# A change to a kernel

A Trainium2 kernel in raw Bass. Each change is traced through the code before it is run; then its result is given, and at the end why.

## The inputs

From the reference program:

~~~python
kernel_name = 'mk_gnn_ffn_d1_gnn_r32_7e50d7'
~~~

The reference program's inputs, by name, type and shape:

~~~text
x: float32 [3125, 256]
src: int32 [50000]
dst: int32 [50000]
L0_gnn_conv_weight: float32 [256, 256]
L0_gnn_conv_bias: float32 [256]
L0_gnn_self_weight: float32 [256, 256]
L0_gnn_bias: float32 [256]
L0_gnn_gamma: float32 [256]
L0_gnn_beta: float32 [256]
L0_ffn_gate_w: float32 [256, 8]
L0_ffn_gate_b: float32 [8]
L0_ffn_w1: float32 [8, 256, 1024]
L0_ffn_b1: float32 [8, 1024]
L0_ffn_w2: float32 [8, 1024, 256]
L0_ffn_b2: float32 [8, 256]
~~~

## The kernel

This version passes the check below. Parts that the changes do not touch are left out, as marked.

~~~python
from contextlib import ExitStack
from math import ceil
import concourse.bass as bass
from concourse import mybir
ALU = mybir.AluOpType
ACT = mybir.ActivationFunctionType
AX_X = mybir.AxisListType.X
F32 = mybir.dt.float32
F32R = mybir.dt.float32r
BF16 = mybir.dt.bfloat16
I32 = mybir.dt.int32
NT = 25
MARGIN = 4
BATCH = 8
DPG = 2
TB = 3
XG = 5
EPS = 1e-5
ROUND = 12582912.0
NOWHERE = 1.0e6
FLT_MAX = 3.4028234663852886e38
CAPACITY_FACTOR = 1.25
INFINITE = 1.0e4
LG = 4
T_BANKS = (5, 6, 7)
TURN = 3
E_BANKS = (4, 1)
L_BANKS = (2, 3)
def gnn_then_moe(nc, x, src, dst, conv_w, conv_b, self_w, self_b, gamma, beta,
                 gate_w, gate_b, w1, b1, w2, b2, out):
    N, D = x.shape
    E = src.shape[0]
    NX, _, F = w1.shape
    NP = N // NT
    NCH = E // NP
    CPT = NCH // NT
    WIN = CPT + 2 * MARGIN
    RING = 2 * CPT
    NB = WIN // BATCH
    KD = D // 128
    KF = F // 128
    CAP = max(1, ceil(CAPACITY_FACTOR * N / NX))
    SLOTS = 512
    SP4 = ceil(CAP / 4)
    SC = 4 * SP4
    TOK, PRB, RES = D, D + 1, D + 4
    ROW = RES + D
    GRP = 100
    NG = NCH // GRP
    HALVES = ((0, KD * F), (KD * F, KD * F + KF * D))
    BN_POOL = (1, 2, 3)
    ROUTES = ((0, 3 * LG), (3 * LG, NT))
    NQ = ceil(NT / LG)
    TX = NT // XG
    DC = NCH // (XG * DPG)
    NDEG = XG * DPG
    def owner(t):
        if t // TX == XG - 1:
            return "dve"
        return "pool" if t // TX >= 1 and t % TX >= 2 else "act"
    def h2_count(who, tiles):
        return sum(owner(t) == who for t in range(tiles))
    assert NT * NP == N and NCH * NP == E and CPT * NT == NCH and SC <= SLOTS
    assert WIN % BATCH == 0 and MARGIN * 2 == BATCH and NT % 2 == 1 and NX % 2 == 0
    table = nc.dram_tensor("message_table", (N, D), F32).ap()
    slots = nc.dram_tensor("dispatched_rows", (NX * SLOTS, ROW), F32).ap()
    with ExitStack() as ctx:
        def sb(name, shape, dt=F32):
            return ctx.enter_context(nc.sbuf_tensor(name, shape, dt))
        def sem(name):
            return ctx.enter_context(nc.semaphore(name))
        FB = 4
# ... lines 73 to 77 left out
        class Part:
            def __init__(self, start, size):
                self.at, self.end = arena_at + start, arena_at + start + size
            def place(self, name, shape, dt=F32):
                size = 2 if dt == BF16 else 4
                for n in shape[1:]:
                    size *= n
                t = nc.alloc_sbuf_tensor_at(name, shape, dt, offset=self.at)
                self.at += ceil(size / 32) * 32
                assert self.at <= self.end, name
                return t
        starts = [0, part_a, part_a + part_b, part_a + part_b + part_c, part_a + part_b + part_c + part_d,
                  part_a + part_b + part_c + part_d + part_e]
        def part(n):
            return Part(starts[n], (part_a, part_b, part_c, part_d, part_e, part_f)[n])
        XY = part(0).place("XY", [NP, NT, ROW])
        Y = XY[:, :, 0:D]
        X = XY[:, :, RES:ROW]
        Z = part(1).place("Z", [NP, NT, D])
        G = part(2).place("G", [NP, RING, D])
        OH = part(3).place("OH", [NP, WIN, NP])
# ... lines 99 to 109 left out
        p = part(2)
        lgT = p.place("lgT", [NX, 2, LG * NP])
        t8a = p.place("t8a", [NP, NT, NX])
        t8b = p.place("t8b", [NP, NT, NX])
        raw = part(5).place("raw", [128, KD * F + KF * D])
        w_hi, w_lo = [], []
# ... lines 116 to 122 left out
        R = p.place("R", [SP4, 2, 4, D])
# ... lines 124 to 132 left out
        def w1_of(a):
            return a[:, 0:KD * F].rearrange("p (k f) -> p k f", k=KD)
        def w2_of(a):
            return a[:, KD * F:].rearrange("p (k d) -> p k d", k=KF)
        empty = sb("empty", [SP4, 1, ROW])
        ident = sb("ident", [128, 128])
# ... lines 139 to 163 left out
        std = sb("std", [NP, NT])
        rstd = sb("rstd", [NP, NT])
        nmr = sb("nmr", [NP, NT])
        rstd1 = sb("rstd1", [NP, NT])
        sqdeg = sb("sqdeg", [NT, NP])
# ... lines 169 to 175 left out
        bnr = sb("bnr", [NP, 4, D])
        lg = sb("lg", [NP, NT, NX])
        pick = sb("pick", [NP, NT, NX], BF16)
        v25 = sb("v25", [NP, 5, NT])
        slot_i = sb("slot_i", [NP, NT], I32)
        tok_i = sb("tok_i", [SP4, 2, 4], I32)
        PS = ctx.enter_context(nc.psum_tensor("PS", [128, 8, 512], F32))
# ... lines 183 to 215 left out
        out_init = sem("out_init")
        var2_ready, std2_ready, nmr_ready, h2_turned, h2T_ready = (
            sem(s) for s in ("var2_ready", "std2_ready", "nmr_ready", "h2_turned", "h2T_ready"))
        h2_ready = {who: sem(f"h2_ready_{who}") for who in ("act", "pool", "dve")}
        logits_done, logits_copied, logits_turned = (
            sem(s) for s in ("logits_done", "logits_copied", "logits_turned"))
        shifted, exped, picked, counted, slots_ready, probs_ready, scattered = (
            sem(s) for s in ("shifted", "exped", "picked", "counted", "slots_ready", "probs_ready", "scattered"))
        raw_ld = [sem(f"raw_ld{half}") for half in range(2)]
        w_hi_ready, w_lo_ready = sem("w_hi_ready"), sem("w_lo_ready")
# ... lines 226 to 232 left out
        NCONST = 10
        block = ctx.enter_context(nc.Block())
        def one(n):
            return bass.ds(n, 1)
        def hold(eng, s, n):
            eng.wait_ge(s, n)
            eng.sem_inc(passed, 1)
        def past(n):
            return n + 1
        def free(g, k):
            return TX * g + max(0, k - 1)
        @block.sync
        def _(sp):
            def edge_list(a):
                return a.rearrange("(k p j) -> p k j", k=NG, j=NP)
            sp.dma_start(erow[:, 0], edge_list(dst)).then_inc(dst_ld, 16)
            xt = x.rearrange("(t p) d -> p t d", p=NP)
# ... lines 250 to 253 left out
            def weights(e, first=False):
                sources = (w1[one(e)].rearrange("a (k p) f -> p (a k) f", p=128),
                           w2[one(e)].rearrange("a (k p) d -> p (a k) d", p=128))
                for half, (place, source) in enumerate(zip((w1_of(raw), w2_of(raw)), sources)):
                    if not first:
                        sp.wait_ge(w_hi_ready, 2 * e - 1 + half)
                        sp.wait_ge(w_lo_ready, 2 * e - 1 + half)
                    sp.dma_start(place, source).then_inc(raw_ld[half], 16)
            def load_rows(e, b):
                sp.dma_start(R[:, b], slots[bass.ds(e * SLOTS, SC), 0:D]
                             .rearrange("(p j) c -> p j c", j=4)).then_inc(r_ld[b], 16)
            def load_tail(e, b):
                sp.dma_start(tail[:, b], slots[bass.ds(e * SLOTS, SC), D:ROW]
                             .rearrange("(p j) c -> p j c", j=4)).then_inc(tail_ld[b], 16)
            weights(0, True)
            sp.wait_ge(consts, NCONST)
            for e in range(NX):
                sp.dma_start(slots[e * SLOTS:e * SLOTS + SC, :].rearrange("(p j) c -> p j c", j=4),
                             empty[:].to_broadcast([SP4, 4, ROW])).then_inc(empties_stored, 16)
            tt = table.rearrange("(t p) d -> p t d", p=NP)
            for g in range(XG):
# ... lines 275 to 287 left out
            sp.wait_ge(out_init, 16 * XG)
            sp.dma_start(b2row[:], b2.rearrange("(a e) d -> a e d", a=1).to_broadcast([SP4, NX, D])).then_inc(b2_ld, 16)
            def inputs(e, b):
                sp.wait_ge(r_turned, e - 1)
                load_rows(e, b)
                weights(e)
            def tokens(e, i, b):
                sp.wait_ge(y_ready, e - 1)
                load_tail(e, b)
                sp.wait_ge(placed[b], 64 * i)
                sp.sem_inc(yb_free, 1)
# ... lines 299 to 310 left out
        def _(pool):
# ... lines 312 to 344 left out
            pool.tensor_tensor(Y[:, a:z, :], Y[:, a:z, :],
                               dinv[:, a:z].unsqueeze(2).to_broadcast([NP, TX, D]), ALU.mult).then_inc(y_scaled[4], 1)
            pool.wait_ge(table_stored, 16 * XG)
            def gather_half(half, i):
# ... lines 349 to 385 left out
            for n, g in enumerate(BN_POOL):
                piece = Z[:, g * TX:(g + 1) * TX, :]
                pool.tensor_tensor(piece, piece, bnr[:, 2].unsqueeze(1).to_broadcast([NP, TX, D]),
                                   ALU.mult).then_inc(pool_step, 1)
                pool.wait_ge(pool_step, 4 + n)
                pool.tensor_tensor(piece, piece, bnr[:, 3].unsqueeze(1).to_broadcast([NP, TX, D]),
                                   ALU.add).then_inc(bn_part, 1)
            for t in range(NT):
                if owner(t) == "pool":
                    pool.wait_ge(nmr_ready, 2 + t // TX + 1)
                    pool.tensor_scalar(Y[:, t, :], X[:, t, :], rstd[:, t:t + 1], nmr[:, t:t + 1],
                                       ALU.mult, ALU.add).then_inc(h2_ready["pool"], 1)
            for n, (t0, t1) in enumerate(ROUTES):
                pool.wait_ge(slots_ready, n + 1)
                pool.wait_ge(probs_ready, n + 1)
                for who in h2_ready:
                    if h2_count(who, t1) > 0:
                        pool.wait_ge(h2_ready[who], h2_count(who, t1))
                for t in range(t0, t1):
                    if t == 0:
                        pool.wait_ge(empties_stored, 16 * NX)
                    pool.indirect_dma_start(
                        out=slots, out_offset=bass.IndirectOffsetOnAxis(ap=slot_i[:, t:t + 1], axis=0),
                        in_=XY[:, t, :], in_offset=None,
                        bounds_check=NX * SLOTS - 1, oob_is_err=False).then_inc(scattered, 16)
            pool.wait_ge(scattered, 16 * NT)
            pool.wait_ge(out_init, 16 * XG)
            def low_parts(e, b):
                for half, (a, z) in enumerate(HALVES):
                    hold(pool, w_hi_ready, 2 * e + half + 1)
                    pool.tensor_tensor(w_lo[b][:, a:z], raw[:, a:z], w_hi[b][:, a:z].bitcast(F32),
                                       ALU.subtract).then_inc(w_lo_ready, 1)
            def place_rows(e, b):
                hold(pool, y_ready, e + 1)
                for j in range(4):
                    pool.indirect_dma_start(
                        out=out, out_offset=bass.IndirectOffsetOnAxis(ap=tok_i[:, b, j:j + 1], axis=0),
                        in_=yb[:, b, j, :], in_offset=None,
                        bounds_check=N - 1, oob_is_err=False).then_inc(placed[b], 16)
# ... lines 425 to 432 left out
        def _(act):
# ... lines 434 to 436 left out
            for c, v in enumerate((conv_b, self_b, gamma, beta)):
                act.dma_start(rows[:, c], v.rearrange("(a d) -> a d", a=1).to_broadcast([NP, D])).then_inc(rows_ld, 16)
            act.dma_start(wg[:], gate_w.rearrange("(k p) e -> p k e", p=128)).then_inc(gate_ld, 16)
            act.dma_start(gb[:], gate_b.rearrange("(e a) -> e a", a=1)).then_inc(gate_ld, 16)
# ... lines 441 to 448 left out
            def copy_hT(g, k):
                act.wait_ge(h_turned, past(TX * g + k + 1))
                act.wait_ge(xw_done, past(free(g, k)))
                act.activation(hT[:, k % 2], PS[:, 3 + k % 2, 0:KD * NP].rearrange("p (k n) -> p k n", k=KD),
                               ACT.Copy).then_inc(hT_ready, 1)
            def copy_xw(g, k):
                act.wait_ge(xw_done, past(TX * g + k + 1))
                act.activation(Y[:, one(TX * g + k), :].rearrange("p a d -> p (a d)"), PS[0:NP, 5 + k % 2, 0:D],
                               ACT.Copy).then_inc(xw_copied, 1)
# ... lines 458 to 463 left out
            def layernorm(g, first, k):
                act.wait_ge(h_turned, past(TX * (g - 1) + k + 1))
                t = one(first + k)
                act.activation(h5[:, k], X[:, t, :].rearrange("p a d -> p (a d)"), ACT.Identity, bias=nmr[:, t],
                               scale=rstd[:, t]).then_inc(h_ready, 1)
            act.wait_ge(nmr_ready, 1)
            for k in range(TX):
                layernorm(XG, 0, k)
# ... lines 472 to 481 left out
            def stage(i, half, first=False):
                if not first:
                    for s in range(half * CPT, (half + 1) * CPT):
                        act.wait_ge(gathered[s], 16 * i)
                act.activation(idx[:, half * CPT:(half + 1) * CPT],
                               srcT[:, bass.ds(RING * i + half * CPT, CPT)], ACT.Copy).then_inc(idx_staged, 1)
            stage(0, 0, True)
            stage(0, 1, True)
            def copy_self(g, first, k):
                act.wait_ge(xw_done, past(TX * g + k + 1))
                act.activation(Z[:, one(first + k), :].rearrange("p a d -> p (a d)"), PS[0:NP, 5 + k % 2, 0:D],
                               ACT.Copy).then_inc(xw_copied, 1)
            def second_lap(g, first, last=False):
                for k in range(TX):
                    copy_hT(g, k)
                    if k >= 1:
                        copy_self(g, first, k - 1)
                    if not last:
                        layernorm(g + 1, first + TX, k)
                copy_self(g, first, TX - 1)
            with act.Fori(XG, 2 * XG - 1) as g:
                second_lap(g, TX * (g - XG))
            second_lap(2 * XG - 1, NT - TX, last=True)
            def high_parts(e, b):
                for half, (a, z) in enumerate(HALVES):
                    act.wait_ge(raw_ld[half], 16 * (e + 1))
                    act.activation(w_hi[b][:, a:z], raw[:, a:z], ACT.Copy).then_inc(w_hi_ready, 1)
            def square(t, b, done):
                act.wait_ge(dev_ready, t + 1)
                act.activation(dev[:, b, 1], dev[:, b, 0], ACT.Square).then_inc(done, 1)
            def two_squares(i):
                stage(i, 0)
                square(2 * i - 2, 0, squared)
                stage(i, 1)
                square(2 * i - 1, 1, squared)
            two_squares(1)
            act.wait_ge(missed, 1)
            high_parts(0, 0)
            with act.Fori(2, NT // 2) as i:
                two_squares(i)
            stage(NT // 2, 0)
            square(NT - 3, 0, squared)
            square(NT - 2, 1, squared)
            square(NT - 1, 0, squared)
            act.wait_ge(flag_ready, 1)
            late = act.value_load(flag[0:1, 0:1], min_val=0, max_val=E)
            with act.If(late > 0):
                with act.Fori(0, NT) as t:
                    act.wait_ge(fx_dev, t + 1)
                    act.activation(dev[:, 0, 1], dev[:, 0, 0], ACT.Square).then_inc(fx_squared, 1)
            act.wait_ge(bn_scale, 1)
            act.activation(bnr[:, 1], bnr[:, 0], ACT.Sqrt, bias=eps[0:NP, 0:1]).then_inc(bnstd, 1)
            act.wait_ge(gate_ld, 32)
            def copy_h2T(t):
                act.wait_ge(h2_turned, t + 1)
                if t >= TB:
                    act.wait_ge(logits_done, t - TB + 1)
                act.activation(hT[:, t % TB], PS[:, T_BANKS[t % TB], 0:KD * NP].rearrange("p (k n) -> p k n", k=KD),
                               ACT.Copy).then_inc(h2T_ready, 1)
            def copy_logits(q):
                n = min(LG, NT - LG * q)
                act.wait_ge(logits_done, LG * q + n)
                if q >= 2:
                    act.wait_ge(logits_turned, q - 1)
                act.activation(lgT[:, q % 2, 0:n * NP], PS[0:NX, E_BANKS[q % 2], 0:n * NP], ACT.Identity,
                               bias=gb[:]).then_inc(logits_copied, 1)
            def copy_tile(t):
                copy_h2T(t)
                if t % LG == AFTER - 1 and t >= LG:
                    copy_logits(t // LG - 1)
            AFTER = 2
            for g in range(XG):
                act.wait_ge(var2_ready, g + 1)
                act.activation(std[:, g * TX:(g + 1) * TX], mv[:, g * TX:(g + 1) * TX, 1], ACT.Sqrt,
                               bias=eps[0:NP, 0:1]).then_inc(std2_ready, 1)
                if g >= 1:
                    for t in range((g - 1) * TX, g * TX):
                        copy_tile(t)
                if g < XG - 1:
                    act.wait_ge(nmr_ready, 2 + g + 1)
                for t in range(g * TX, (g + 1) * TX):
                    if owner(t) == "act":
                        act.activation(Y[:, t, :], X[:, t, :], ACT.Identity, bias=nmr[:, t:t + 1],
                                       scale=rstd[:, t:t + 1]).then_inc(h2_ready["act"], 1)
            def exp_part(n):
                t0, t1 = ROUTES[n]
                act.wait_ge(shifted, n + 1)
                act.activation(t8b[:, t0:t1], t8a[:, t0:t1], ACT.Exp).then_inc(exped, 1)
            for t in range((XG - 1) * TX, NT):
                copy_tile(t)
                if t == NT - 1 - TURN:
                    exp_part(0)
            for q in range(NQ - 2, NQ):
                copy_logits(q)
            exp_part(1)
            act.wait_ge(b1_ready, 1)
            def high_rows(e):
                act.wait_ge(r_turned, e + 1)
                act.activation(buf_hi[:], PS[:, 0:KD, 0:SC], ACT.Copy).then_inc(buf_hi_ready, 1)
            def hidden(e):
                for f in range(KF):
                    act.wait_ge(hid_done, KF * e + f + 1)
                    act.wait_ge(hid_lo_ready, past(KF * e + f - 1) if f >= 2 else past(KF * e))
                    act.activation(hid[:, f % 2], PS[:, 2 + f % 2, 0:SC], ACT.Relu,
                                   bias=b1c[:, one(KF * e + f)]).then_inc(hid_relu, 1)
                    act.wait_ge(hid_relu, KF * e + f + 1)
                    act.wait_ge(ffn_done, past(e))
                    act.activation(hid_hi[:, f], hid[:, f % 2], ACT.Copy).then_inc(hid_hi_ready, 1)
            high_rows(0)
            act.wait_ge(scattered, 16 * NT)
            act.wait_ge(out_init, 16 * XG)
            hidden(0)
            high_parts(1, 1)
            high_rows(1)
            with act.Fori(1, NX // 2) as i:
                for b in range(2):
                    hidden(2 * i - 1 + b)
                    high_rows(2 * i + b)
                    high_parts(2 * i + b, b)
            hidden(NX - 1)
        @block.tensor
        def _(pe):
            for s in (h_turned, xw_done, ffn_done):
                pe.sem_inc(s, 1)
            pe.sem_inc(deg_counted, DPG)
            pe.wait_ge(ident_ready, 1)
            idn = ident[0:NP, 0:NP]
            def turn_edges(which):
                pe.wait_ge(erow_conv, which + 1)
                for k in range(NG):
                    mm = pe.transpose(PS[0:NP, which, k * GRP:(k + 1) * GRP], erow_f[:, which, k],
                                      ident[0:GRP, 0:GRP])
                mm.then_inc(erow_turned, 1)
            turn_edges(0)
            def turn_h(g, k):
                pe.wait_ge(h_ready, TX * g + k + 1)
                pe.wait_ge(hT_ready, past(free(g, k)))
                for c in range(KD):
                    mm = pe.transpose(PS[:, 3 + k % 2, c * NP:(c + 1) * NP], h5[:, k, c * 128:(c + 1) * 128], idn)
                mm.then_inc(h_turned, 1)
            def times_w(g, k, which):
                pe.wait_ge(hT_ready, past(TX * g + k + 1))
                pe.wait_ge(xw_copied, past(free(g, k)))
                for c in range(KD):
                    mm = pe.matmul(PS[0:NP, 5 + k % 2, 0:D], hT[:, k % 2, c], wcs[:, c, which * D:(which + 1) * D],
                                   start=(c == 0), stop=(c == KD - 1))
                mm.then_inc(xw_done, 1)
            def count(g, b):
                pe.wait_ge(onehot_deg, DPG * g + b + 1)
                for k in range(DC):
                    mm = pe.matmul(PS[0:NT, 2, 0:NP], onq[:, b, :, k], onr[:, b, :, k],
                                   start=False, stop=False, skip_group_check=True)
                mm.then_inc(deg_counted, 1)
# ... lines 635 to 672 left out
            def sum_dev(t, b, ready, stop=False):
                pe.wait_ge(ready, t + 1)
                for c in range(2):
                    mm = pe.matmul(PS[0:NP, 2 + c, 0:D], ones[:], dev[:, b, c], start=False, stop=stop,
                                   skip_group_check=True)
                return mm
            def zero_sums():
                for c in range(2):
                    pe.matmul(PS[0:NP, 2 + c, 0:D], nought[:], rows[:, 0], start=True, stop=False,
                              skip_group_check=True)
# ... lines 683 to 688 left out
            def two_tiles(i):
                aggregate(2 * i, 0, -MARGIN, 0, WIN, i)
                sum_dev(2 * i - 2, 0, squared).then_inc(dev_summed, 1)
                aggregate(2 * i + 1, 1, half, 0, WIN, i)
                sum_dev(2 * i - 1, 1, squared).then_inc(dev_summed, 1)
            two_tiles(1)
            pe.wait_ge(missed, 1)
            pe.matmul(PS[0:1, 7, 0:1], ones[:, 0:1], missing[:], start=True, stop=True).then_inc(missed_sum, 1)
            with pe.Fori(2, NT // 2) as i:
                two_tiles(i)
            aggregate(NT - 1, 0, -MARGIN, 0, CPT + MARGIN, NT // 2)
            sum_dev(NT - 3, 0, squared).then_inc(dev_summed, 1)
            sum_dev(NT - 2, 1, squared).then_inc(dev_summed, 1)
            sum_dev(NT - 1, 0, squared, stop=True).then_inc(dev_summed, 1)
            pe.wait_ge(flag_ready, 1)
            late = pe.value_load(flag[0:1, 0:1], min_val=0, max_val=E)
            with pe.If(late > 0):
                with pe.Fori(0, NCH) as c:
                    with pe.Fori(0, NT) as t:
                        pe.wait_ge(fx_gathered, 16 * (c + 1))
                        pe.wait_ge(fx_onehot, NT * c + t + 1)
                        pe.matmul(PS[0:NP, 4, 0:D], OH[:, 0], G[:, 0, :], start=True, stop=True).then_inc(fx_mm, 1)
                zero_sums()
                with pe.Fori(0, NT) as t:
                    sum_dev(t, 0, fx_squared).then_inc(fx_summed, 1)
            pe.wait_ge(gate_ld, 32)
            def turn_h2(t):
                pe.wait_ge(h2_ready[owner(t)], h2_count(owner(t), t + 1))
                if t >= TB:
                    pe.wait_ge(h2T_ready, t - TB + 1)
                for k in range(KD):
                    mm = pe.transpose(PS[:, T_BANKS[t % TB], k * NP:(k + 1) * NP], Y[:, t, k * 128:(k + 1) * 128], idn)
                mm.then_inc(h2_turned, 1)
            def logits(t):
                q, n = t // LG, t % LG
                pe.wait_ge(h2T_ready, t + 1)
                if n == 0 and q >= 2:
                    pe.wait_ge(logits_copied, q - 1)
                for k in range(KD):
                    mm = pe.matmul(PS[0:NX, E_BANKS[q % 2], n * NP:(n + 1) * NP], wg[:, k], hT[:, t % TB, k],
                                   start=(k == 0), stop=(k == KD - 1))
                mm.then_inc(logits_done, 1)
            def turn_logits(q):
                pe.wait_ge(logits_copied, q + 1)
                for t in range(LG * q, min(NT, LG * (q + 1))):
                    mm = pe.transpose(PS[0:NP, L_BANKS[t >= ROUTES[1][0]], t * NX:(t + 1) * NX],
                                      lgT[:, q % 2, (t % LG) * NP:(t % LG + 1) * NP], ident[0:NX, 0:NX])
                mm.then_inc(logits_turned, 1)
            def count_tokens(n):
                t0, t1 = ROUTES[n]
                pe.wait_ge(picked, n + 1)
                counts = PS[0:NP, 0, 0:NT * NX].rearrange("p (t e) -> p t e", e=NX)
                pe.matmul(counts[:, t0:t1], upper[:], pick[:, t0:t1], start=True, stop=False, skip_group_check=True)
                for t in range(t1 - 1):
                    a = max(t + 1, t0)
                    mm = pe.matmul(counts[:, a:t1], ones_bf[:], pick[:, t].unsqueeze(1).to_broadcast([NP, t1 - a, NX]),
                                   start=False, stop=(t == t1 - 2), skip_group_check=True)
                mm.then_inc(counted, 1)
            for t in range(NT):
                turn_h2(t)
                if t >= TB - 1:
                    done = t - TB + 1
                    logits(done)
                    if done % LG == 2 and done >= LG:
                        turn_logits(done // LG - 1)
                if t == NT - 1 - TURN:
                    count_tokens(0)
            for t in range(NT - TB + 1, NT):
                logits(t)
            for q in range(NQ - 2, NQ):
                turn_logits(q)
            count_tokens(1)
            def turn_rows(e, i, b):
                pe.wait_ge(r_ld[b], 16 * (i + 1))
                for j in range(4):
                    for k in range(KD):
                        mm = pe.transpose(PS[:, k, j * SP4:(j + 1) * SP4], R[:, b, j, k * 128:(k + 1) * 128],
                                          ident[0:SP4, 0:SP4])
                mm.then_inc(r_turned, 1)
            def hidden(e, b):
                pe.wait_ge(buf_hi_ready, e + 1)
                pe.wait_ge(buf_lo_ready, e + 1)
                pe.wait_ge(w_hi_ready, 2 * e + 1)
                pe.wait_ge(w_lo_ready, 2 * e + 1)
                h, l = w1_of(w_hi[b]), w1_of(w_lo[b])
                for f in range(KF):
                    cols = slice(f * 128, (f + 1) * 128)
                    if f >= 2:
                        pe.wait_ge(hid_relu, KF * e + f - 1)
                    for k in range(KD):
                        pe.matmul(PS[:, 2 + f % 2, 0:SC], h[:, k, cols], buf_hi[:, k], start=(k == 0), stop=False)
                        pe.matmul(PS[:, 2 + f % 2, 0:SC], h[:, k, cols], buf_lo[:, k], start=False, stop=False)
                        mm = pe.matmul(PS[:, 2 + f % 2, 0:SC], l[:, k, cols], buf_hi[:, k],
                                       start=False, stop=(k == KD - 1))
                    mm.then_inc(hid_done, 1)
            def results(e, b):
                pe.wait_ge(w_hi_ready, 2 * e + 2)
                pe.wait_ge(w_lo_ready, 2 * e + 2)
                pe.wait_ge(y_copied, past(4 * e))
                h, l = w2_of(w_hi[b]), w2_of(w_lo[b])
                for f in range(KF):
                    pe.wait_ge(hid_lo_ready, past(KF * e + f + 1))
                    for j in range(4):
                        cols = slice(j * SP4, (j + 1) * SP4)
                        o = PS[0:SP4, 4 + j, 0:D]
                        pe.matmul(o, hid_hi[:, f, cols], h[:, f], start=(f == 0), stop=False)
                        pe.matmul(o, hid_hi[:, f, cols], l[:, f], start=False, stop=False)
                        mm = pe.matmul(o, hid_lo[:, f, cols], h[:, f], start=False, stop=(f == KF - 1))
                mm.then_inc(ffn_done, 1)
            turn_rows(0, 0, 0)
            hidden(0, 0)
            turn_rows(1, 0, 1)
            results(0, 0)
            with pe.Fori(1, NX // 2) as i:
                hidden(2 * i - 1, 1)
                turn_rows(2 * i, i, 0)
                results(2 * i - 1, 1)
                hidden(2 * i, 0)
                turn_rows(2 * i + 1, i, 1)
                results(2 * i, 0)
            hidden(NX - 1, 1)
            results(NX - 1, 1)
        @block.vector
        def _(dve):
            done = [0]
            def link(ins):
                done[0] += 1
                ins.then_inc(dve_step, 1)
                dve.wait_ge(dve_step, done[0])
            def flat(a):
                return a.rearrange("p a d -> p (a d)")
            for s in (y_copied, hid_lo_ready):
                dve.sem_inc(s, 1)
# ... lines 822 to 824 left out
            def layer_stats(g, ready):
                for t in range(g * TX, (g + 1) * TX):
                    ins = dve.bn_stats(stats[:, t], X[:, t, :])
                link(ins)
                for t in range(g * TX, (g + 1) * TX):
                    ins = dve.bn_aggr(mv[:, t], stats[:, t])
                ins.then_inc(ready, 1)
            def layer_rstd(g, root):
                dve.wait_ge(root, g + 1)
                return dve.reciprocal(rstd[:, g * TX:(g + 1) * TX], std[:, g * TX:(g + 1) * TX])
            for g in range(XG):
                dve.wait_ge(x_ld[g], 16)
                layer_stats(g, var_ready)
                if g == 0:
                    dve.wait_ge(erow_turned, 1)
                    link(dve.tensor_copy(dstT[:], PS[0:NP, 0, 0:NCH]))
                    link(dve.tensor_scalar(qf[:], dstT[:], 1.0 / NP, 0.5 / NP - 0.5, ALU.mult, ALU.add))
                    link(dve.tensor_scalar(rf[:], qf[:], ROUND, None, ALU.add))
                    link(dve.tensor_scalar(qf[:], rf[:], ROUND, None, ALU.subtract))
                    dve.tensor_copy(q_bf[:], qf[:])
                    link(dve.scalar_tensor_tensor(out=r_bf[:], in0=qf[:], scalar=-float(NP), in1=dstT[:],
                                                  op0=ALU.mult, op1=ALU.add))
                if g == 1:
                    dve.wait_ge(src_ld, 16)
# ... lines 849 to 853 left out
            dve.wait_ge(rstd_ready, NT)
            dve.scalar_tensor_tensor(out=nmr[:], in0=mv[:, :, 0], scalar=-1.0, in1=rstd[:], op0=ALU.mult,
                                     op1=ALU.mult).then_inc(nmr_ready, 1)
            dve.tensor_scalar(rstd1[:], rstd[:], 1.0, None, ALU.add).then_inc(nmr_ready, 1)
            def layernorm(g, first):
                dve.wait_ge(h_turned, past(TX * g))
                for k in range(TX):
                    dve.tensor_scalar(h5[:, k], flat(X[:, one(first + k), :]), mv[:, one(first + k), 0],
                                      rstd[:, one(first + k)], ALU.subtract, ALU.mult).then_inc(h_ready, 1)
            with dve.Fori(0, XG) as g:
                layernorm(g, TX * g)
                for b in range(DPG):
                    dve.wait_ge(deg_counted, DPG * g + b + 1)
                    c = bass.ds(DC * (DPG * g + b), DC)
                    dve.tensor_tensor(onq[:, b], q_bf[:, c].unsqueeze(1).to_broadcast([NP, NT, DC]), lanes[:, 0:NT],
                                      ALU.is_equal)
                    dve.tensor_tensor(onr[:, b], r_bf[:, c].unsqueeze(1).to_broadcast([NP, NP, DC]), lanes[:],
                                      ALU.is_equal).then_inc(onehot_deg, 1)
            dve.wait_ge(degsqrt_turned, 1)
            dve.reciprocal(dinv[:], PS[0:NP, 0, 0:NT]).then_inc(dinv_ready, 1)
            dve.wait_ge(dinv_ready, 1)
            dve.wait_ge(xw_copied, past(NT))
            for g in range(2):
                a, z = g * TX, (g + 1) * TX
                dve.tensor_tensor(Y[:, a:z, :], Y[:, a:z, :], dinv[:, a:z].unsqueeze(2).to_broadcast([NP, TX, D]),
                                  ALU.mult).then_inc(y_scaled[g], 1)
            def onehot_tile(t, par, skip, end, first=False):
                n = end - skip
                dve.tensor_scalar(dloc[:, par, skip:end], dstT[:, bass.ds(CPT * t - MARGIN + skip, n)],
                                  tile0[:, one(t)], None, ALU.subtract).then_inc(dloc_ready, 1)
                dve.wait_ge(dloc_ready, t + 1)
                for b in range(NB):
                    if not first:
                        dve.wait_ge(batch_done, NB * (t - 1) + b + 1)
                    for k in range(max(skip, b * BATCH), min(end, (b + 1) * BATCH)):
                        ins = dve.tensor_scalar(OH[:, k], lane[:], dloc[:, par, k:k + 1], None, ALU.is_equal)
                    ins.then_inc(onehots, 1)
            onehot_tile(0, 0, MARGIN, WIN, first=True)
            dve.wait_ge(nmr_ready, 2)
            dve.wait_ge(rows_ld, 64)
            link(dve.tensor_tensor(bnr[:, 0], rows[:, 0], rows[:, 1], ALU.add))
            with dve.Fori(XG, 2 * XG) as g:
                first = TX * (g - XG)
                dve.wait_ge(h_ready, TX * (g + 1))
                for k in range(TX):
                    t = one(first + k)
                    ins = dve.tensor_scalar(flat(X[:, t, :]), flat(X[:, t, :]), rstd1[:, t], nmr[:, t],
                                            ALU.mult, ALU.add)
                ins.then_inc(xh_ready, 1)
                dve.wait_ge(xw_copied, past(TX * (g + 1)))
                piece = Z[:, bass.ds(first, TX), :]
                dve.tensor_tensor(piece, piece, bnr[:, 0].unsqueeze(1).to_broadcast([NP, TX, D]), ALU.add) \
                   .then_inc(z_biased, 1)
            for g in range(XG):
                dve.wait_ge(y_scaled[g], TX if g in (2, 3) else 1)
            dve.wait_ge(z_biased, XG)
            def own_messages(t):
                dve.scalar_tensor_tensor(out=flat(Z[:, one(t), :]), in0=flat(Y[:, one(t), :]), scalar=dinv[:, one(t)],
                                         in1=flat(Z[:, one(t), :]), op0=ALU.mult, op1=ALU.add).then_inc(own_added, 1)
            def finish_tile(t, par):
                dve.wait_ge(own_added, t + 1)
                dve.wait_ge(batch_done, NB * (t + 1))
                dve.scalar_tensor_tensor(out=flat(Z[:, one(t), :]), in0=PS[0:NP, par, 0:D], scalar=dinv[:, one(t)],
                                         in1=flat(Z[:, one(t), :]), op0=ALU.mult, op1=ALU.add).then_inc(z_done, 1)
            def deviate(t, b, first=False):
                if not first:
                    dve.wait_ge(dev_summed, t - 1)
                dve.tensor_tensor(dev[:, b, 0], flat(Z[:, one(t), :]), shift[:], ALU.subtract).then_inc(dev_ready, 1)
            dve.memset(nought[:], 0.0)
            link(dve.memset(XY[:, :, D:RES], 0.0))
            link(dve.tensor_copy(XY[:, :, TOK], tokid[:]))
            own_messages(0)
            onehot_tile(1, 1, 0, WIN)
# ... lines 927 to 940 left out
            link(dve.tensor_tensor(qf[:], dstT[:], hi[:], ALU.is_ge))
            link(dve.tensor_tensor(rf[:], rf[:], qf[:], ALU.add))
            dve.reduce_sum(missing[:], rf[:], axis=AX_X).then_inc(missed, 1)
            link(dve.scalar_tensor_tensor(out=qf[:], in0=dstT[:], scalar=1.0, in1=rf[:], op0=ALU.add, op1=ALU.mult))
            link(dve.tensor_scalar(qf[:], qf[:], -1.0, None, ALU.add))
            dve.wait_ge(missed_sum, 1)
            dve.tensor_copy(flag[:], PS[0:1, 7, 0:1]).then_inc(flag_ready, 1)
# ... lines 948 to 964 left out
            deviate(NT - 2, 1)
            finish_tile(NT - 1, 0)
            dve.wait_ge(z_done, NT)
            deviate(NT - 1, 0)
            late = dve.value_load(flag[0:1, 0:1], min_val=0, max_val=E)
            with dve.If(late > 0):
                with dve.Fori(0, NCH) as c:
                    dve.tensor_scalar(fx_loc[:], tile0[:], -1.0, qf[:, one(c)], ALU.mult, ALU.add) \
                       .then_inc(fx_located, 1)
                    dve.tensor_copy(fx_idx[:], srcT[:, one(c)]).then_inc(fx_staged, 1)
                    with dve.Fori(0, NT) as t:
                        dve.wait_ge(fx_located, c + 1)
                        dve.tensor_scalar(OH[:, 0], lane[:], fx_loc[:, one(t)], None, ALU.is_equal) \
                           .then_inc(fx_onehot, 1)
                        dve.wait_ge(fx_mm, NT * c + t + 1)
                        dve.scalar_tensor_tensor(out=flat(Z[:, one(t), :]), in0=PS[0:NP, 4, 0:D],
                                                 scalar=dinv[:, one(t)], in1=flat(Z[:, one(t), :]),
                                                 op0=ALU.mult, op1=ALU.add).then_inc(fx_added, 1)
                        dve.wait_ge(fx_added, NT * c + t + 1)
                dve.wait_ge(dev_summed, NT)
                with dve.Fori(0, NT) as t:
                    dve.tensor_tensor(dev[:, 0, 0], flat(Z[:, one(t), :]), shift[:], ALU.subtract).then_inc(fx_dev, 1)
                    hold(dve, fx_summed, t + 1)
            dve.wait_ge(dev_summed, NT)
            link(dve.tensor_scalar(bnr[:, 3], PS[0:NP, 2, 0:D], 1.0 / N, None, ALU.mult))
            dve.tensor_tensor(shift[:], shift[:], bnr[:, 3], ALU.add)
            link(dve.tensor_tensor(bnr[:, 2], bnr[:, 3], bnr[:, 3], ALU.mult))
            dve.scalar_tensor_tensor(out=bnr[:, 0], in0=PS[0:NP, 3, 0:D], scalar=1.0 / N, in1=bnr[:, 2],
                                     op0=ALU.mult, op1=ALU.subtract).then_inc(bn_scale, 1)
            dve.wait_ge(bnstd, 1)
            link(dve.reciprocal(bnr[:, 2], bnr[:, 1]))
            link(dve.tensor_tensor(bnr[:, 2], bnr[:, 2], rows[:, 2], ALU.mult))
            link(dve.tensor_tensor(bnr[:, 3], shift[:], bnr[:, 2], ALU.mult))
            dve.tensor_tensor(bnr[:, 3], rows[:, 3], bnr[:, 3], ALU.subtract).then_inc(bn_rows, 1)
            dve.wait_ge(bn_rows, 1)
            def layer_norms(g):
                link(layer_rstd(g, std2_ready))
                a, z = g * TX, (g + 1) * TX
                dve.scalar_tensor_tensor(out=nmr[:, a:z], in0=mv[:, a:z, 0], scalar=-1.0, in1=rstd[:, a:z],
                                         op0=ALU.mult, op1=ALU.mult).then_inc(nmr_ready, 1)
            def scale_and_shift(g):
                piece = Z[:, g * TX:(g + 1) * TX, :]
                link(dve.tensor_tensor(piece, piece, bnr[:, 2].unsqueeze(1).to_broadcast([NP, TX, D]), ALU.mult))
                link(dve.tensor_tensor(piece, piece, bnr[:, 3].unsqueeze(1).to_broadcast([NP, TX, D]), ALU.add))
            scale_and_shift(0)
            for g in range(XG):
                a, z = g * TX, (g + 1) * TX
                if g in BN_POOL:
                    dve.wait_ge(bn_part, g - BN_POOL[0] + 1)
                dve.scalar_tensor_tensor(out=X[:, a:z, :], in0=Z[:, a:z, :], scalar=0.0, in1=X[:, a:z, :],
                                         op0=ALU.max, op1=ALU.add).then_inc(x2_ready, 1)
                dve.wait_ge(x2_ready, g + 1)
                layer_stats(g, var2_ready)
                if g >= 1:
                    layer_norms(g - 1)
                if g == 1:
                    scale_and_shift(XG - 1)
            layer_norms(XG - 1)
            dve.wait_ge(nmr_ready, 2 + XG)
            for t in range(NT):
                if owner(t) == "dve":
                    dve.tensor_scalar(Y[:, t, :], X[:, t, :], rstd[:, t:t + 1], nmr[:, t:t + 1],
                                      ALU.mult, ALU.add).then_inc(h2_ready["dve"], 1)
            counts = PS[0:NP, 0, 0:NT * NX].rearrange("p (t e) -> p t e", e=NX)
            def route(n):
                t0, t1 = ROUTES[n]
                nt = t1 - t0
                best, total, chosen, place, lost = (v25[:, c, t0:t1] for c in range(5))
                def wide(a):
                    return a.unsqueeze(2).to_broadcast([NP, nt, NX])
                logit = PS[0:NP, L_BANKS[n], 0:NT * NX].rearrange("p (t e) -> p t e", e=NX)[:, t0:t1]
                work, picks = lg[:, t0:t1], pick[:, t0:t1]
                dve.wait_ge(logits_turned, ceil(t1 / LG))
                link(dve.tensor_reduce(best, logit, AX_X, ALU.max))
                dve.tensor_tensor(t8a[:, t0:t1], logit, wide(best), ALU.subtract).then_inc(shifted, 1)
                link(dve.tensor_tensor(work, logit, wide(best), ALU.is_equal))
                link(dve.tensor_tensor(work, work, rank[:, t0:t1], ALU.mult))
                link(dve.tensor_reduce(chosen, work, AX_X, ALU.max))
                dve.tensor_tensor(picks, work, wide(chosen), ALU.is_equal).then_inc(picked, 1)
                dve.wait_ge(picked, n + 1)
                dve.wait_ge(counted, n + 1)
                link(dve.tensor_tensor(work, counts[:, t0:t1], picks, ALU.mult))
                link(dve.tensor_reduce(place, work, AX_X, ALU.add))
                dve.tensor_scalar(lost, place, float(CAP), NOWHERE, ALU.is_gt, ALU.mult)
                link(dve.scalar_tensor_tensor(out=place, in0=chosen, scalar=-float(SLOTS), in1=place,
                                              op0=ALU.mult, op1=ALU.add))
                dve.scalar_tensor_tensor(out=slot_i[:, t0:t1], in0=place, scalar=float(NX * SLOTS - 1), in1=lost,
                                         op0=ALU.add, op1=ALU.add).then_inc(slots_ready, 1)
            def probabilities(n):
                t0, t1 = ROUTES[n]
                dve.wait_ge(exped, n + 1)
                link(dve.tensor_reduce(v25[:, 1, t0:t1], t8b[:, t0:t1], AX_X, ALU.add))
                dve.reciprocal(XY[:, t0:t1, PRB], v25[:, 1, t0:t1]).then_inc(probs_ready, 1)
            for n in range(len(ROUTES)):
                route(n)
                probabilities(n)
            def low_rows(e):
                dve.wait_ge(buf_hi_ready, e + 1)
                dve.tensor_tensor(buf_lo[:], PS[:, 0:KD, 0:SC], buf_hi[:].bitcast(F32),
                                  ALU.subtract).then_inc(buf_lo_ready, 1)
            def low_hidden(e):
                for f in range(KF):
                    dve.wait_ge(hid_hi_ready, KF * e + f + 1)
                    dve.tensor_tensor(hid_lo[:, f], hid[:, f % 2], hid_hi[:, f].bitcast(F32),
                                      ALU.subtract).then_inc(hid_lo_ready, 1)
            base, LINKS = done[0], 7
            def take_results(e, b):
                dve.wait_ge(ffn_done, past(e + 1))
                dve.wait_ge(yb_free, e + 1)
                for j in range(4):
                    dve.tensor_tensor(yb[:, b, j], PS[0:SP4, 4 + j, 0:D], flat(b2row[:, one(e), :]),
                                      ALU.add).then_inc(y_copied, 1)
            def finish(e, i, b):
                n = 0
                def then(ins):
                    nonlocal n
                    n += 1
                    ins.then_inc(dve_step, 1)
                    hold(dve, dve_step, LINKS * e + (base + n))
                hold(dve, tail_ld[b], 16 * (i + 1))
                dve.tensor_copy(tok_i[:, b], tail[:, b, :, TOK - D])
                dve.wait_ge(y_copied, past(4 * e + 4))
                for j in range(4):
                    ins = dve.tensor_scalar(yb[:, b, j], yb[:, b, j], tail[:, b, j, PRB - D:PRB - D + 1], None,
                                            ALU.mult)
                then(ins)
                y = yb[:, b].rearrange("p j d -> p (j d)")
                then(dve.tensor_scalar(fin_a[:], y, FLT_MAX, None, ALU.is_le))
                then(dve.scalar_tensor_tensor(out=fin_b[:], in0=y, scalar=-FLT_MAX, in1=fin_a[:],
                                              op0=ALU.is_ge, op1=ALU.subtract))
                then(dve.tensor_scalar(fin_b[:], fin_b[:], INFINITE, None, ALU.mult))
                then(dve.scalar_tensor_tensor(out=fin_a[:].bitcast(I32), in0=y, scalar=-FLT_MAX, in1=fin_a[:],
                                              op0=ALU.is_ge, op1=ALU.mult))
                then(dve.copy_predicated(fin_b[:], fin_a[:].bitcast(I32), y))
                then(dve.tensor_tensor(yb[:, b], fin_b[:].rearrange("p (j d) -> p j d", j=4),
                                       tail[:, b, :, RES - D:ROW - D], ALU.add))
                dve.sem_inc(y_ready, 1)
                assert n == LINKS
            low_rows(0)
            low_hidden(0)
            low_rows(1)
            dve.wait_ge(b2_ld, 16)
            with dve.Fori(1, NX // 2) as i:
                take_results(2 * i - 2, 0)
                low_hidden(2 * i - 1)
                low_rows(2 * i)
                finish(2 * i - 2, i - 1, 0)
                take_results(2 * i - 1, 1)
                low_hidden(2 * i)
                low_rows(2 * i + 1)
                finish(2 * i - 1, i - 1, 1)
            take_results(NX - 2, 0)
            low_hidden(NX - 1)
# ... lines 1118 to 1120 left out
INPUTS = ["x", "src", "dst", "L0_gnn_conv_weight", "L0_gnn_conv_bias", "L0_gnn_self_weight", "L0_gnn_bias",
          "L0_gnn_gamma", "L0_gnn_beta", "L0_ffn_gate_w", "L0_ffn_gate_b", "L0_ffn_w1", "L0_ffn_b1",
          "L0_ffn_w2", "L0_ffn_b2"]
def kernel(**inputs):
# ... lines 1125 to 1129 left out
    for name in INPUTS:
        a = np.ascontiguousarray(inputs[name])
        arrays[f"in_{name}"] = a
        args.append(nc.dram_tensor(f"in_{name}", a.shape, mybir.dt.from_np(a.dtype), kind="ExternalInput").ap())
    shape = arrays["in_x"].shape
    args.append(nc.dram_tensor("out", shape, F32, kind="ExternalOutput").ap())
    gnn_then_moe(nc, *args)
    r = run_bass_kernel_spmd(nc, [arrays], core_ids=[0])
    return r.results[0]["out"]
~~~

## The check

Each version is built for the chip and then run in the instruction-level simulator with its race detector on. The run must end, and the outputs must be finite and agree with the reference within bounds. A version can fail by a data race, a semaphore race, a deadlock, NaN or inf, wrong values, a read of memory that it has not written, or a refusal by the build. The simulator fills memory that was never written with NaN and refuses most reads of bytes that still belong to an earlier tile.

## Change 1, to the kernel above

~~~diff
--- before.py
+++ after.py
@@ -549,7 +549,7 @@
                 copy_h2T(t)
                 if t % LG == AFTER - 1 and t >= LG:
                     copy_logits(t // LG - 1)
-            AFTER = 2
+            AFTER = 1
             for g in range(XG):
                 act.wait_ge(var2_ready, g + 1)
                 act.activation(std[:, g * TX:(g + 1) * TX], mv[:, g * TX:(g + 1) * TX, 1], ACT.Sqrt,
@@ -749,7 +749,7 @@
                 if t >= TB - 1:
                     done = t - TB + 1
                     logits(done)
-                    if done % LG == 2 and done >= LG:
+                    if done % LG == 0 and done >= LG:
                         turn_logits(done // LG - 1)
                 if t == NT - 1 - TURN:
                     count_tokens(0)
@@ -1019,19 +1019,12 @@
                     layer_norms(g - 1)
                 if g == 1:
                     scale_and_shift(XG - 1)
-            layer_norms(XG - 1)
-            dve.wait_ge(nmr_ready, 2 + XG)
-            for t in range(NT):
-                if owner(t) == "dve":
-                    dve.tensor_scalar(Y[:, t, :], X[:, t, :], rstd[:, t:t + 1], nmr[:, t:t + 1],
-                                      ALU.mult, ALU.add).then_inc(h2_ready["dve"], 1)
             counts = PS[0:NP, 0, 0:NT * NX].rearrange("p (t e) -> p t e", e=NX)
-            def route(n):
+            def choose(n):
                 t0, t1 = ROUTES[n]
-                nt = t1 - t0
-                best, total, chosen, place, lost = (v25[:, c, t0:t1] for c in range(5))
+                best, chosen = v25[:, 0, t0:t1], v25[:, 1, t0:t1]
                 def wide(a):
-                    return a.unsqueeze(2).to_broadcast([NP, nt, NX])
+                    return a.unsqueeze(2).to_broadcast([NP, t1 - t0, NX])
                 logit = PS[0:NP, L_BANKS[n], 0:NT * NX].rearrange("p (t e) -> p t e", e=NX)[:, t0:t1]
                 work, picks = lg[:, t0:t1], pick[:, t0:t1]
                 dve.wait_ge(logits_turned, ceil(t1 / LG))
@@ -1041,6 +1034,10 @@
                 link(dve.tensor_tensor(work, work, rank[:, t0:t1], ALU.mult))
                 link(dve.tensor_reduce(chosen, work, AX_X, ALU.max))
                 dve.tensor_tensor(picks, work, wide(chosen), ALU.is_equal).then_inc(picked, 1)
+            def place(n):
+                t0, t1 = ROUTES[n]
+                chosen, place, lost = (v25[:, c, t0:t1] for c in range(1, 4))
+                work, picks = lg[:, t0:t1], pick[:, t0:t1]
                 dve.wait_ge(picked, n + 1)
                 dve.wait_ge(counted, n + 1)
                 link(dve.tensor_tensor(work, counts[:, t0:t1], picks, ALU.mult))
@@ -1053,11 +1050,20 @@
             def probabilities(n):
                 t0, t1 = ROUTES[n]
                 dve.wait_ge(exped, n + 1)
-                link(dve.tensor_reduce(v25[:, 1, t0:t1], t8b[:, t0:t1], AX_X, ALU.add))
-                dve.reciprocal(XY[:, t0:t1, PRB], v25[:, 1, t0:t1]).then_inc(probs_ready, 1)
-            for n in range(len(ROUTES)):
-                route(n)
-                probabilities(n)
+                link(dve.tensor_reduce(v25[:, 4, t0:t1], t8b[:, t0:t1], AX_X, ALU.add))
+                dve.reciprocal(XY[:, t0:t1, PRB], v25[:, 4, t0:t1]).then_inc(probs_ready, 1)
+            choose(0)
+            layer_norms(XG - 1)
+            dve.wait_ge(nmr_ready, 2 + XG)
+            for t in range(NT):
+                if owner(t) == "dve":
+                    dve.tensor_scalar(Y[:, t, :], X[:, t, :], rstd[:, t:t + 1], nmr[:, t:t + 1],
+                                      ALU.mult, ALU.add).then_inc(h2_ready["dve"], 1)
+            place(0)
+            probabilities(0)
+            choose(1)
+            place(1)
+            probabilities(1)
             def low_rows(e):
                 dve.wait_ge(buf_hi_ready, e + 1)
                 dve.tensor_tensor(buf_lo[:], PS[:, 0:KD, 0:SC], buf_hi[:].bitcast(F32),
~~~

### Trace

1. The hunks in order.
- Hunk 1: `AFTER = 2` becomes 1. This moves ACT's `copy_logits` to the tiles with `t % LG == 0`. It touches lgT, the E_BANKS (4, 1), and the semaphores logits_done and logits_copied.
- Hunk 2: PE calls `turn_logits` at `done % LG == 0` instead of 2. It touches L_BANKS (2, 3) and logits_turned.
- Hunk 3: DVE's `layer_norms(XG - 1)` and the "dve" h2 tiles leave their place. `route` is split into `choose` and `place`, and `chosen` moves to v25 column 1.
- Hunk 4: `place(n)` starts with place and lost in columns 2 and 3.
- Hunk 5: probabilities move to v25 column 4. The new DVE order is choose(0), layer_norms(4), h2 of group 4, place(0), probabilities(0), choose(1), place(1), probabilities(1).

2. Constants: NT=25, XG=5, TX=5, LG=4, TB=3, NQ=7, ROUTES=((0,12),(12,25)). `owner`: tiles 0-4 are act. In groups 1 to 3, the tiles with `t % 5` of 0 or 1 are act (5, 6, 10, 11, 15, 16) and the rest are pool. Tiles 20-24 are dve.

3. ACT under hunk 1. `if t % LG == AFTER - 1 and t >= LG` now holds at t=4, 8, 12, 16, 20, 24, with q = 0 to 5. The old code had t=5, 9, 13, 17, 21. The tail `for q in range(NQ - 2, NQ)` then calls q=5 and q=6. So q=5 would be copied at t=24 (24//4-1=5) and again in the tail. In the old code t=21 gave q=4 and t=25 does not exist, so q=5 came only from the tail. The new code makes an extra `copy_logits(5)`, which would raise logits_copied to 8. Whether that is ever reached depends on the earlier tiles.

4. PE under hunk 2. `done` runs 0 to 22, so `done % 4 == 0 and done >= 4` gives 4, 8, 12, 16, 20 and q = 0 to 4; the tail gives 5 and 6. Each q is turned once. The old set 6, 10, 14, 18, 22 also gave q = 0 to 4. The PE side keeps its count of seven.

5. Question: can ACT's first moved call, `copy_logits(0)` inside `copy_tile(4)`, get its logits? It waits `act.wait_ge(logits_done, LG * q + n)`, which is logits_done >= 4, so `logits(3)` must finish. PE's loop is `turn_h2(t)` and then, if `t >= TB - 1`, `logits(t - TB + 1)`. Trips: t=2 gives logits(0), t=3 logits(1), t=4 logits(2), t=5 logits(3). The wait of 4 is met only after PE passes `turn_h2(5)`.

6. `turn_h2(5)` waits `pe.wait_ge(h2_ready[owner(t)], h2_count(owner(t), t + 1))`. owner(5): 5//5=1, and `t % TX >= 2` is false, so the owner is "act". h2_count("act", 6) is 6.

7. Where does ACT make its sixth h2 tile? Its group loop runs as follows.
- g=0: waits var2_ready 1 and writes std. No copies are made (`if g >= 1`). It waits nmr_ready 3, then normalises tiles 0-4, so h2_ready["act"] is 5.
- g=1: waits var2_ready 2 and writes std. It then runs `for t in range((g - 1) * TX, g * TX): copy_tile(t)` over t=0..4, and only afterwards the loop that writes Y for tiles 5 and 6.
At t=4, `copy_h2T(4)` waits h2_turned 5 and logits_done 2, which PE delivers by its t=4. Then `copy_logits(0)` waits logits_done >= 4, while tile 5 lies behind it on the same ACT queue.

8. The cycle has two links. ACT waits for logits_done 4, which needs `logits(3)` on PE. PE stands before it in `turn_h2(5)` with h2_ready["act"] at 5 of 6, and the sixth increment is an ACT instruction behind ACT's wait. The Trainium skill gives each engine its own instruction stream, synchronised only through semaphores, and ACT's queue as strict FIFO, so neither side can step past.

9. Could another increment free it? PE's opening increments cover only `h_turned, xw_done, ffn_done`, plus deg_counted. The printed increments of logits_done are all `mm.then_inc(logits_done, 1)` in `logits`, and `act` appears in h2_ready only through the ACT activation. logits_done stops at 3 (logits 0, 1, 2). A seeded logits_done would have to be in the left-out lines, but every wait on it here counts without `past()`, unlike the seeded `h_turned`, `xw_done` and `ffn_done`.

10. The old placement, worked with the same numbers: the first `copy_logits(0)` was at t=5, in group g=2's copies. By then ACT had written tiles 5 and 6 at the end of g=1, so `turn_h2(5)` passed and logits(3) came. This agrees with the old `AFTER = 2` and shows that the move by one tile crosses a group boundary.

11. DVE's new order. choose(0) waits logits_turned >= ceil(12/4)=3, before layer_norms(4). turn_logits(2) comes at done=12, PE's t=14, and waits logits_copied 3. None of these arrive, since logits_copied stays 0. DVE therefore joins the standstill after var2_ready 5 and layer_norms(3). Without the ACT stop, q=2 would be copied at ACT's t=12, in g=3, needing PE's t=13, a pool tile whose statistics come from layer_norms(2). That part alone would not need DVE's group 4.

12. v25 columns: choose writes 0 and 1, place reads 1 and writes 2 and 3, and probabilities use 4; v25 is `[NP, 5, NT]`. Each read of a column is ordered after its write, by a link or by picked. `place(0)` follows `choose(0)` with picked waited. In `place`, the local name place hides the function only inside it. No build fault appears. `AFTER` is bound before the first `copy_tile` call.

13. Partly left out: aggregate, gather_half and kernel; none of them bears on the cycle.

14. Weighing: the extra `copy_logits(5)` of step 3 lies beyond the standstill. Everything before `copy_tile(4)` in this phase is unchanged. The cycle between ACT and PE holds on every schedule, so the forecast is that the run stops there with ACT at logits_done 4, PE at h2_ready["act"] 6, and DVE at logits_turned 3.

Verdict before the run: it deadlocks (chance of passing: 2 in 100).

### Result

The version deadlocked.

~~~text
DeadlockException: Deadlock detected!
simulate(): machine quiescent with 27 timeline(s) still parked — deadlock:
  core 0 I-127: parked on SemWait { wait: SyncWait { sync_type: semaphore, id: 205, ant_name: Some("x2_ready"), wait_mode: sem_ge_imm, wait_value: Some(5), wait_reg: None }, receive_overhead_ns: 0 }
  core 0 I-1329: parked on SemWait { wait: SyncWait { sync_type: semaphore, id: 215, ant_name: Some("logits_done"), wait_mode: sem_ge_imm, wait_value: Some(4), wait_reg: None }, receive_overhead_ns: 8 }
  core 0 I-2494: parked on SemWait { wait: SyncWait { sync_type: semaphore, id: 212, ant_name: Some("h2_ready_act"), wait_mode: sem_ge_imm, wait_value: Some(6), wait_reg: None }, receive_overhead_ns: 12 }
  core 0 I-4383: parked on SemWait { wait: SyncWait { sync_type: semaphore, id: 208, ant_name: Some("std2_ready"), wait_mode: sem_ge_imm, wait_value: Some(3), wait_reg: None }, receive_overhead_ns: 7 }
[cut]
~~~

## Trying a fix

Steps 5 to 8 found it: `logits_done` 4 is ACT's wait in `copy_tile(4)`, `h2_ready_act` 6 PE's in `turn_h2(5)`. `AFTER = 1` set it off. DVE stops earlier than step 11 said, at `std2_ready` 3. AFTER 2 also removes step 3's duplicate `copy_logits(5)`. The message is cut.

~~~diff
--- before.py
+++ after.py
@@ -550,5 +550,5 @@
                 if t % LG == AFTER - 1 and t >= LG:
                     copy_logits(t // LG - 1)
-            AFTER = 1
+            AFTER = 2
             for g in range(XG):
                 act.wait_ge(var2_ready, g + 1)
~~~

ACT copies q = 0 to 4 at tiles 5, 9, 13, 17, 21, and the tail copies 5 and 6, seven in all. PE's trip 4q + 5 supplies the logits; its turn at trip 4q + 6 follows. `choose(0)` needs turn 2, at PE trip 14, which needs nothing from `layer_norms(4)`. The main risk is a fault of the new DVE order that the stop hid; the columns of `v25` and the bank reads look ordered. Chance of passing: 90 in 100.

The patched version passed the check.

The run confirms that with `AFTER = 2` the ACT and PE waits resolve and that the new DVE order passes; the patched version was not run on a chip. The patch cures the fault and adds no wait. It gives up the earlier `copy_logits`; the earlier `turn_logits` and `choose(0)` stay, neither tested alone. The condition in `copy_tile` could be mended instead, by skipping tile 24 and moving `copy_logits(0)` from tile 4 to tile 5; only skipping tile 4 would leave q = 0 uncopied. No run tried this.

## Why change 1 failed

The deciding rule comes from the code: a wait must not need an increment that stands behind it on the same queue. Before the change, the first `copy_logits` came in group 2's copies, after ACT had written its tiles of group 1, and that placement protected the wait.

A chip would hang too, because the cycle holds on every schedule; the Trainium skill's page on debugging hangs lists unsatisfiable semaphore waits as a cause. No chip run shows it.

The trace in hindsight. The forecast was right. Steps 5 to 8 decided it.

Step 11 is false in "DVE therefore joins the standstill after var2_ready 5 and layer_norms(3)": DVE stops in trip g=3, inside `layer_norms(2)`, with four increments of var2_ready issued. Step 14 repeats it in "DVE at logits_turned 3"; DVE never reaches `choose(0)`.

Step 9 leaned on left-out lines for the start value of logits_done; the parked wait settles that doubt.

The second fault, step 3's extra `copy_logits(5)` at t=24, recounts correctly: eight increments of logits_copied against seven groups. No run reached it, and the patched version does not have it, since `AFTER = 2` never selects t=24.

To carry over. When a change moves a waiting call within a software-pipelined loop, take each trip that makes the call, find which later tile the other engine must process to meet the wait, and check that the waiting engine has already issued its own part of that tile. Recount the last trip against the tail loop too.
